# A change to a kernel

A Trainium2 kernel in raw Bass. Each change is traced through the code before it is run; then its result is given, and at the end why.

## The inputs

From the reference program:

~~~python
kernel_name = 'mk_gnn_ffn_d1_gnn_r32_2f77c2'
~~~

The reference program's inputs, by name, type and shape:

~~~text
x: float32 [3125, 256]
src: int32 [53125]
dst: int32 [53125]
edge_weight: float32 [53125]
L0_gnn_weight: float32 [256, 256]
L0_gnn_bias: float32 [256]
L0_ffn_Wg: float32 [256, 8]
L0_ffn_bg: float32 [8]
L0_ffn_W1: float32 [8, 256, 1024]
L0_ffn_b1: float32 [8, 1024]
L0_ffn_W2: float32 [8, 1024, 256]
L0_ffn_b2: float32 [8, 256]
~~~

## The kernel

This version passes the check below. Parts that the changes do not touch are left out, as marked.

~~~python
import concourse.bass as bass
# ... lines 2 to 8 stand in the diff
    def mark(self, ins):
        self.n += 1
        ins.then_inc(self.sem, 1)
        return self.n
    def need(self, n):
        self.eng.wait_ge(self.sem, n)
    def own(self, ins):
        self.need(self.mark(ins))
class EdgeSems:
    def __init__(self, sem, name, ring):
        self.idx = sem(f"s_{name}_idx")
        self.window = sem(f"s_{name}_window")
        self.used = sem(f"s_{name}_used")
# ... lines 22 to 25 left out
        self.index, self.first, self.blocks, self.nodes = index, first_block * rows, blocks, blocks * rows
        self.a, self.z = first_block, first_block + blocks
class NodeSet:
    def __init__(self, index, chunks, nodes_up_to, tile):
        self.index, self.chunks = index, chunks
        self.last = chunks[-1]
        self.room = index + -(-nodes_up_to // tile)
class ChunkSems:
    def __init__(self, sem, chunks):
        self.x = [sem(f"s_chunk_x{c.index}") for c in chunks]
        self.stored = [sem(f"s_stored{c.index}") for c in chunks]
        self.sent = [sem(f"s_sent{c.index}") for c in chunks]
# ... lines 38 to 42 left out
class TileSems:
    def __init__(self, sem, halves):
# ... lines 45 to 48 left out
        self.result, self.biased, self.weighed, self.stored, self.ready = (
            sem(f"s_{n}") for n in ("result", "biased", "weighed", "stored", "ready"))
        self.added = [sem(f"s_added{h}") for h in range(halves)]
def gnn_moe_layer(nc, x, src, dst, edge_w, w_gnn, b_gnn, w_gate, b_gate, w1, b1, w2, b2, out):
    f32, f32r, i32 = mybir.dt.float32, mybir.dt.float32r, mybir.dt.int32
    ACT, ALU, AX = mybir.ActivationFunctionType, mybir.AluOpType, mybir.AxisListType
    N, D = x.shape
    E = src.shape[0]
    X = w_gate.shape[1]
    H = w1.shape[2]
    KD, KH = D // 128, H // 128
    EPS = 1e-5
    NEG = -3.0e38
    P, NB, CB = 125, 25, 5
# ... lines 63 to 65 left out
    T = 256
    TH = T // 128
    NQ = KH // 2
    SC = 1024
    STEPS = KD * H // SC
    assert PAD_ROWS == 2 * T and KD * H == KH * D
    GT, WIN, NR = 4, 48, 8
    GE = GT * 128
    NG = -(-E // GE)
    NP = NG // 2
    RING = NR * GT
    QUADS = NG // NR
    assert NP * 2 == NG and QUADS * NR == NG
    LAST = E - (NG - 1) * GE
# ... lines 80 to 82 left out
    CHUNKS, SETS = [], []
    for blocks in CHUNK_BLOCKS:
        a = len(CHUNKS)
        for n in blocks:
            CHUNKS.append(Chunk(len(CHUNKS), CHUNKS[-1].z if CHUNKS else 0, n, P))
        SETS.append(NodeSet(len(SETS), CHUNKS[a:], CHUNKS[-1].z * P, T))
    L0 = len(CHUNK_BLOCKS[0])
    CM = max(c.blocks for c in CHUNKS)
    STILL = len(SETS) - 1
    NV = STILL * X
    ROOM = SETS[-1].room
    TPE = ROOM - STILL
    MAX_TILES = NV + X + (2 * N - X) // T
    NT = MAX_TILES + 2
    AHEAD = NV - 1
    NTR = NT - AHEAD
    assert CHUNKS[-1].z == NB
    MORE = 369
    COMPLETE = [-(-((c.first + c.nodes) * E // N + MORE) // (2 * GE)) for c in CHUNKS[:-1]] + [NP]
    def pairs_beside(c):
        return c.blocks + 1 if c.index < L0 - 1 else 1
# ... lines 104 to 123 stand in the diff
    for v, e in enumerate(VISITS):
        still = v >= X and v % X < 2
        LOADS.append(LOADS[v - 1 - 2 * (v % X)] if still else max(LOADS, default=-1) + 1)
    WEIGHTS = [VISITS[LOADS.index(n)] for n in range(max(LOADS) + 1)]
    def is_new(v):
        return 2 <= v < len(VISITS) and LOADS[v] not in LOADS[:v]
    SPLIT_AT = {1 + n: (n // (2 * STEPS), 1 + n // STEPS % 2, n % STEPS) for n in range(4 * STEPS)}
    assert max(SPLIT_AT) < COMPLETE[0] and len(SPLIT_AT) == X
    WIDE = D + 3
    xn_d = nc.dram_tensor("xn_d", (N, D), f32, kind="Internal").ap()
    y_d = nc.dram_tensor("y_d", ((X * ROOM + 1) * T, WIDE), f32, kind="Internal").ap()
    r_d = nc.dram_tensor("r_d", ((AHEAD) * T, D), f32, kind="Internal").ap()
# ... lines 136 to 142 left out
    EDGE_ROWS = ((0, 96), (96, NG - 1))
    with ExitStack() as ctx:
        def sb(name, shape, dt=f32, stack=ctx):
            return stack.enter_context(nc.sbuf_tensor(name, shape, dt))
# ... lines 147 to 156 left out
        fill = sb("fill", [128, TH, WIDE])
# ... lines 158 to 160 left out
        slot_ph = sb("slot_ph", [128, TH])
        pad_i = sb("pad_i", [128, TH], i32)
        node_row = sb("node_row", [128, NB])
        chunk_end = sb("chunk_end", [1, len(CHUNKS) - 1])
        bias_bc = sb("bias_bc", [128, D])
        bg_bc = sb("bg_bc", [128, X])
        wg_sb = sb("wg_sb", [128, KD, X])
        wn_sb = sb("wn_sb", [128, KD, D])
        b1_in = sb("b1_in", [X * KH, 128])
        b1_t = sb("b1_t", [128, X * KH])
        b2_bc = sb("b2_bc", [128, X, D])
# ... lines 172 to 180 left out
        idx_ring = sb("idx_ring", [128, RING], i32)
        G = sb("G", [128, RING, D])
        S = sb("S", [128, RING, WIN])
        xr = sb("xr", [P, 2, CM, D])
# ... lines 185 to 203 left out
        trow_i, expert_i = sb("trow_i", [1, NTR], i32), sb("expert_i", [1, NTR], i32)
        first_i, end_i = sb("first_i", [1, X], i32), sb("end_i", [1, X], i32)
        slot_tab = sb("slot_tab", [128, NT, TH])
        add_i = sb("add_i", [128, TH], i32)
        def weight_parts(k):
            with ExitStack() as under:
                raw = [sb(f"w1_raw_{k}", [128, KD, H], f32, under), sb(f"w2_raw_{k}", [128, KH, D], f32, under)]
            w1_lo, w2_lo = sb(f"w1_lo_{k}", [128, KD, H], f32r), sb(f"w2_lo_{k}", [128, KH, D], f32r)
            w1_hi, w2_hi = sb(f"w1_hi_{k}", [128, KD, H], f32r), sb(f"w2_hi_{k}", [128, KH, D], f32r)
# ... lines 213 to 216 left out
        with ExitStack() as early:
            x_sb = sb("x_sb", [P, NB, D], f32, early)
            xn_sb = sb("xn_sb", [P, NB, D], f32, early)
            e_int, xe_int = (sb(n, [NG, GE], i32, early) for n in ("e_int", "xe_int"))
            e_f, xe_f, we_f, rel_f = (sb(n, [NG, GE], f32, early) for n in ("e_f", "xe_f", "we_f", "rel_f"))
            base_f = sb("base_f", [NG, 4], f32, early)
        parts.append(weight_parts(1))
        hf = sb("hf", [128, 2, 2, T])
        h_hi = sb("h_hi", [128, KH, T], f32r)
        h_lo = sb("h_lo", [128, KH, T], f32r)
# ... lines 227 to 233 stand in the diff
        ps_h = pb("ps_h", [128, 2, 512])
        ps_o = pb("ps_o", [128, 512])
        ps_g = pb("ps_g", [128, 512])
        ps_y = pb("ps_y", [128, 512])
        ps_m = pb("ps_m", [128, 512])
        ps_agg = pb("ps_agg", [128, 2, 512])
        ps_b1 = ps_m[:, 256:256 + X * KH]
        places = (ps_m[:, 0:256], ps_m[:, 256:512], ps_y[:, 0:256], ps_y[:, 256:512])
        assert D == 256 and CM <= len(places)
# ... lines 243 to 247 left out
        s_fill = [sem(f"s_fill{s.index}") for s in SETS]
        s_old, s_old_i = [sem(f"s_old{n}") for n in range(len(OLD))], [sem(f"s_old_i{n}") for n in range(len(OLD))]
        s_old_added, s_pads = sem("s_old_added"), sem("s_pads")
# ... lines 251 to 257 left out
        pre, main = EdgeSems(sem, "pre", NR), EdgeSems(sem, "main", NR)
        ch = ChunkSems(sem, CHUNKS)
        q = TileSems(sem, TH)
# ... lines 261 to 275 left out
        def fill_rows(eng, s, e):
            a = SETS[s.index - 1].room if s.index else 0
            tiles = s.room - a + (s is SETS[-1] and e == X - 1)
            row = (e * ROOM + a) * T
            rows = y_d[row:row + tiles * T, :].rearrange("(a h p) d -> h p a d", p=128, h=TH)
            for h in range(TH):
                eng.dma_start(rows[h, :, :, :], fill[:, h, :].unsqueeze(1).to_broadcast(
                    [128, tiles, WIDE])).then_inc(s_fill[s.index], 16)
        def bounds(eng, e):
            first = eng.value_load(first_i[0:1, e:e + 1], min_val=1, max_val=MAX_TILES - 1 - AHEAD)
            end = eng.value_load(end_i[0:1, e:e + 1], min_val=2, max_val=MAX_TILES - AHEAD)
# ... lines 287 to 301 left out
        def _(sp):
# ... lines 303 to 322 left out
            def store_x1(c):
                sp.wait_ge(ch.y, c.z)
                for a, z in SPANS:
                    sp.dma_start(of_chunk(out, c)[a:z, :, :],
                                 xr[a:z, c.index % 2, 0:c.blocks, :]).then_inc(ch.stored[c.index], 16)
            load_x(CHUNKS[0])
            load_x(CHUNKS[1])
            sp.wait_ge(s_const, 1)
            sp.dma_start(out[N + T:N + 2 * T, :].rearrange("(h p) d -> p h d", p=128), fill[:, :, 0:D]).then_inc(s_pads, 16)
# ... lines 332 to 335 left out
            sp.dma_start(b2_bc[:, :, :], b2.partition_broadcast(128)).then_inc(s_b2, 16)
            def fill_paced(s, e):
                sp.wait_ge(main.used, RING + 2 * FILL_AT[s.index][e] * GT)
                fill_rows(sp, s, e)
            for e in range(X):
                fill_paced(SETS[0], e)
            for c in SETS[0].chunks:
                if c.index:
                    sp.wait_ge(ch.stored[c.index - 1], 32)
                    load_x(CHUNKS[c.index + 1])
                store_x1(c)
                if c.index < L0 - 1:
                    for e in range(4 * c.index, 4 * c.index + 4):
                        fill_paced(SETS[1], e)
            sp.wait_ge(ch.stored[L0 - 1], 32)
            load_x(CHUNKS[L0 + 1])
            def load_tile(row):
                sp.dma_start(yg[:, :, :], y_d[row, :].rearrange("(h p) d -> p h d", p=128)).then_inc(q.tile_in, 16)
            def tile_row(r):
                return sp.value_load(trow_i[0:1, bass.ds(r, 1)], min_val=0, max_val=X * ROOM) * T
            def rows_sent(s):
                for c in s.chunks:
                    sp.wait_ge(ch.sent[c.index], 32 * c.blocks)
            def first_rows(v):
                row = (VISITS[v] * ROOM + v // X) * T
                return slice(row, row + T)
            def place_free(n):
                sp.wait_ge(q.tile_t, n + 1)
                sp.wait_ge(q.meta, n * 4 + 3)
# ... lines 365 to 371 stand in the diff
                                 r_d[v * T:(v + 1) * T, :].rearrange("(h p) d -> p h d", p=128)).then_inc(s_old[n], 16)
            rows_sent(SETS[0])
            load_tile(first_rows(0))
            place_free(0)
            load_tile(first_rows(1))
            for v in range(NV):
                if v in RANK_AT:
                    store_x1(RANK_AT[v])
                if v - 1 in RANK_AT and RANK_AT[v - 1].index + 2 < len(CHUNKS):
                    sp.wait_ge(ch.stored[RANK_AT[v - 1].index], 32)
                    load_x(CHUNKS[RANK_AT[v - 1].index + 2])
                if v < X:
                    fill_rows(sp, SETS[2], v)
                new_sweep = (v + 2) % X == 0
# ... lines 386 to 397 stand in the diff
                    load_tile(first_rows(v + 2))
            sp.wait_ge(q.route, 1)
            row = tile_row(2)
            place_free(NV)
            load_tile(bass.ds(row, T))
            sp.wait_ge(q.stored, NV * 16)
            load_old(1)
            for e in SWEEP[STILL]:
                first, end = bounds(sp, e)
                with sp.Fori(first, end) as r:
                    row = tile_row(r + 2)
                    place_free(r + AHEAD + 1)
                    load_tile(bass.ds(row, T))
            sp.wait_ge(q.tile_in, (end + AHEAD + 2) * 16)
            sp.sem_inc(s_over, 1)
            for done in ch.stored:
                sp.wait_ge(done, 32)
        @block.gpsimd
        def _(pool):
            own = Order(pool, s_pool).own
            def ramp(to, pattern, base=0, step=0):
                own(pool.iota(to, pattern, base=base, channel_multiplier=step, allow_small_or_imprecise_dtypes=True))
            pool.memset(we_f[:, :], 0.0).then_inc(s_edge_zero, 1)
            own(pool.memset(ident[:, :], 0.0))
            own(pool.affine_select(out=ident[:, :], in_=ident[:, :], compare_op=ALU.not_equal, fill=1.0,
                                   base=0, pattern=[[-1, 128]], channel_multiplier=1))
            pool.sem_inc(s_ident, 1)
            own(pool.memset(ones[:, :], 1.0))
            own(pool.affine_select(out=tri[:, :], in_=ones[:, :], compare_op=ALU.is_gt, fill=0.0,
# ... lines 427 to 432 left out
            ramp(slot_ph[:, :], [[128, TH]], step=1)
            ramp(pad_i[:, :], [[128, TH]], base=N, step=1)
            ramp(room_row[:, :], [[ROOM * T, X]])
            ramp(run[:, :], [[ROOM * T, X]])
            ramp(room_tile[:, :], [[ROOM, X]], base=STILL)
            for k in range(STILL):
                a = SWEEP[k]
                ramp(slot_tab[:, k * X:(k + 1) * X, :], [[(a[1] - a[0]) * ROOM * T, X], [128, TH]],
                     base=(a[0] * ROOM + k) * T, step=1)
            for c in CHUNKS:
                ramp(node_row[:, c.a:c.z], [[1, c.blocks]], base=c.first, step=c.blocks)
            own(pool.memset(fill[:, :, :], 0.0))
            for h in range(TH):
# ... lines 446 to 454 left out
            pool.sem_inc(s_const, 1)
            pool.wait_ge(s_tables, 1)
            n_pre = pool.value_load(before_i[0:1, 0:1], min_val=0, max_val=NWIN)
            pool.wait_ge(s_xn_rows, 32 * NC)
            with pool.If(n_pre):
                with pool.Fori(0, n_pre) as ps:
                    with pool.Fori(0, QUADS) as i:
                        for h in range(RING // 2):
                            pool.wait_ge(pre.idx, (ps * QUADS + i) * (RING // 2) + h + 1)
                            pool.sem_inc(s_go, 1)
                            for k in (2 * h, 2 * h + 1):
                                pool.indirect_dma_start(G[:, k, :], None, xn_d,
                                                        bass.IndirectOffsetOnAxis(idx_ring[:, k:k + 1], 0)).then_inc(pre.gathered[k // GT], 16)
                pool.wait_ge(pre.acc, n_pre * NG + 2)
            pool.sem_inc(s_go, 1)
            def gather_pairs(a, z):
                for n in range(2 * a, 2 * z):
                    for c in range(GT):
                        k = n % NR * GT + c
                        if n >= NR:
                            pool.wait_ge(main.used, n * GT + c + 1)
                        pool.indirect_dma_start(G[:, k, :], None, xn_d,
                                                bass.IndirectOffsetOnAxis(src_t[:, n, c:c + 1], 0)).then_inc(main.gathered[n % NR], 16)
            def send(c):
                s = next(s for s in SETS if c in s.chunks)
                pool.wait_ge(ch.pos, c.index + 1)
                if c is s.chunks[0]:
                    pool.wait_ge(s_fill[s.index], 16 * X * TH)
                pool.sem_inc(s_go, 1)
                for b in range(c.blocks):
                    for j in range(2):
                        pool.indirect_dma_start(y_d, bass.IndirectOffsetOnAxis(pos_i[:, j, c.a + b:c.a + b + 1], 0),
                                                yr[:, c.index % 2, b, :], None).then_inc(ch.sent[c.index], 16)
            def add_old(n, tiles):
                pool.wait_ge(s_old[n], 16 * len([v for tiles in OLD[n] for v in tiles]))
                pool.wait_ge(s_old_i[n], 1)
                pool.wait_ge(s_old_added, 16 * TH * sum(map(len, olds)))
                for v in tiles:
                    for h in range(TH):
                        pool.indirect_dma_start(out, bass.IndirectOffsetOnAxis(old_i[:, v, h:h + 1], 0),
                                                G[:, v * TH + h, :], None, compute_op=ALU.add).then_inc(s_old_added, 16)
# ... lines 496 to 519 stand in the diff
            pool.wait_ge(q.route, 1)
            for i, e in enumerate(SWEEP[STILL]):
                first, end = bounds(pool, e)
                for h in range(TH):
                    pool.wait_ge(q.added[h], first * 16)
                pool.sem_inc(s_go, 1)
                if i in OLD_AT:
                    add_old(1, OLD_AT[i])
                pool.wait_ge(s_old_added, 16 * TH * sum(map(len, olds)))
                with pool.Fori(first, end) as r:
                    add_tile(r - 1)
            add_tile(end - 1)
            for h in range(TH):
                pool.wait_ge(q.added[h], (end + 1) * 16)
        @block.scalar
        def _(act):
            full = (NG - 1) * GE
            def edge_rows(to, a, done, fill_up):
                rows = a[0:full].rearrange("(g j) -> g j", j=GE)
                for first, last in EDGE_ROWS:
                    act.dma_start(to[first:last, :], rows[first:last, :]).then_inc(done, 16)
                act.dma_start(to[NG - 1:NG, 0:LAST], a[full:E].rearrange("(g j) -> g j", g=1)).then_inc(done, 16)
                if fill_up:
                    act.dma_start(to[NG - 1:NG, LAST:GE],
# ... lines 544 to 569 left out
            with act.If(n_pre):
                with act.Fori(0, n_pre) as ps:
                    with act.Fori(0, QUADS) as i:
                        for h in range(RING // 2):
                            act.wait_ge(pre.used, (ps * QUADS + i) * RING + 2 * h + 2)
                            nc.scalar.activation(idx_ring[:, 2 * h:2 * h + 2],
                                                 src_v[:, bass.ds(i * RING + 2 * h, 2)], ACT.Copy).then_inc(pre.idx, 1)
                act.wait_ge(pre.acc, n_pre * NG + 2)
                act.sem_inc(s_over, 1)
# ... lines 579 to 584 left out
            def normalise(c):
                act.wait_ge(ch.scale, c.index + 1)
                if c.index >= 2:
                    act.wait_ge(ch.sent[c.index - 2], 32 * CHUNKS[c.index - 2].blocks)
# ... lines 589 to 603 left out
            for u in sorted(SPLIT_AT):
                act.wait_ge(main.used, RING + 2 * u * GT)
# ... lines 606 to 611 left out
            def hidden(e, g):
                for j in range(NQ):
                    act.wait_ge(q.hidden, g * NQ + j + 1)
                    act.wait_ge(q.h_split, g * NQ + j + 1)
# ... lines 616 to 619 left out
                    act.wait_ge(q.gelu, (g * NQ + j) * 2 + 6)
# ... lines 621 to 631 left out
            for v in range(NV):
# ... lines 633 to 645 left out
                if is_new(v + 2):
                    act.wait_ge(q.hidden, (v + 1) * NQ)
                    load_raw(act, LOADS[v + 2], 1)
                    act.wait_ge(q.result, v + 1)
                    load_raw(act, LOADS[v + 2], 2)
            act.wait_ge(q.route, 1)
            for i, e in enumerate(SWEEP[STILL]):
                v = NV + i
                first, end = bounds(act, e)
# ... lines 655 to 657 left out
                if is_new(v + 2):
                    act.wait_ge(q.hidden, (end + AHEAD) * NQ)
# ... lines 660 to 662 left out
                if is_new(v + 2):
                    act.wait_ge(q.result, end + AHEAD)
                    load_raw(act, LOADS[v + 2], 2)
        @block.tensor
        def _(pe):
            pe.wait_ge(s_ident, 1)
            banks = (ps_h[:, 0, :], ps_h[:, 1, :], ps_y[:, :])
            for k, rows in enumerate((xe_f, we_f, rel_f)):
# ... lines 671 to 676 left out
                for c in range(GT):
                    last = nc.tensor.transpose(banks[k][:, c * NG:(c + 1) * NG], rows[:, c * 128:(c + 1) * 128],
                                               ident[0:NG, 0:NG])
                last.then_inc(s_cols, 1)
            pe.wait_ge(s_low, 2)
            for k in range(2):
                last = nc.tensor.transpose(ps_m[0:1, k * 128:k * 128 + NG], base_f[:, 2 * k:2 * k + 1], ident[0:NG, 0:NG])
            last.then_inc(s_cols, 1)
# ... lines 685 to 690 left out
            pe.sem_inc(pre.used, RING)
            pe.sem_inc(main.used, RING)
            with pe.If(n_pre):
                with pe.Fori(0, n_pre) as ps:
                    with pe.Fori(0, QUADS) as i:
                        for k in range(RING):
                            if k % GT == 0:
                                pe.wait_ge(pre.acc, (ps * QUADS + i) * NR + k // GT + 1)
                            pe.wait_ge(pre.window, (ps * QUADS + i) * RING + k + 1)
                            pe.wait_ge(pre.gathered[k // GT], (ps * QUADS + i + 1) * 16 * GT)
                            for m in range(KD):
                                last = sum_chunk(pre, k, m, k % GT == 0 and m == 0, k % GT == GT - 1 and m == KD - 1)
                            last.then_inc(pre.used, 1)
                pe.wait_ge(pre.acc, n_pre * NG + 2)
            pe.wait_ge(s_b1, 16)
            nc.tensor.transpose(ps_b1, b1_in[:, :], ident[0:X * KH, 0:X * KH]).then_inc(s_turned, 1)
            def group(u, j):
                n = 2 * u + j
                pe.wait_ge(main.acc, n + 1)
                pe.wait_ge(main.window, n + 1)
                pe.wait_ge(main.gathered[n % NR], (n // NR + 1) * 16 * GT)
                for c in range(GT):
                    k = n % NR * GT + c
                    for m in range(KD):
                        last = sum_chunk(main, k, m, c == 0 and m == 0, c == GT - 1 and m == KD - 1)
                    last.then_inc(main.used, 1)
# ... lines 717 to 728 left out
            def linear(c, b):
                if b == c.a:
                    pe.wait_ge(main.acc, COMPLETE[c.index] * 2 + 2)
                v = acc[:, :, c.first:c.first + c.nodes].rearrange("q k (p b) -> q k b p", b=c.blocks)
                place = take_place(c, b, ch.sum)
                for m in range(KD):
                    last = nc.tensor.matmul(place[0:P, 0:D], v[:, m, b - c.a, :], wn_sb[:, m, :],
                                            start=(m == 0), stop=(m == KD - 1))
                last.then_inc(ch.lin, 1)
            def gate(c, b):
# ... lines 739 to 741 left out
                for m in range(KD):
                    last = nc.tensor.matmul(ps_gate[:, (b - c.a) * X:(b - c.a + 1) * X], yt_sb[:, b % 2, m, :],
                                            wg_sb[:, m, :], start=(m == 0), stop=(m == KD - 1))
                last.then_inc(ch.gate, 1)
            def turn(c, b):
                pe.wait_ge(ch.y, b + 1)
                place = take_place(c, b, ch.yt_sb)
                for m in range(KD):
                    last = nc.tensor.transpose(place[:, m * 128:m * 128 + P],
                                               yr[:, c.index % 2, b - c.a, m * 128:(m + 1) * 128], ident[0:P, 0:P])
                last.then_inc(ch.yt, 1)
# ... lines 753 to 758 left out
            for c in SETS[0].chunks:
# ... lines 760 to 781 left out
                done = u + pairs_beside(c)
            def transpose_tile(n):
                pe.wait_ge(q.tile_in, n * 16 + 16)
                for h in range(TH):
                    for m in range(KD):
                        last = nc.tensor.transpose(ps_y[:, m * T + h * 128:m * T + (h + 1) * 128],
                                                   yg[:, h, m * 128:(m + 1) * 128], ident[:, :])
                last.then_inc(q.tile_t, 1)
            def tile(load, g, beside=lambda step: None, summed=None):
                w1_hi, w1_lo, w2_hi, w2_lo = parts_of(load)
                pe.wait_ge(q.y_split, g + 1)
                for j in range(NQ):
                    pe.wait_ge(q.gelu, (g * NQ + j) * 2 + 2)
                    for m2_ in range(2):
# ... lines 796 to 798 left out
                        for n, (m, a, b) in enumerate(terms):
                            last = nc.tensor.matmul(ps_h[:, j % 2, m2_ * T:(m2_ + 1) * T],
                                                    a[:, m, c * 128:(c + 1) * 128], b[:, m, :],
                                                    start=(n == 0), stop=(n == len(terms) - 1))
                    last.then_inc(q.hidden, 1)
# ... lines 804 to 809 left out
                for j in range(NQ):
                    pe.wait_ge(q.h_split, g * NQ + j + 3)
                    for c in (2 * j, 2 * j + 1):
                        for n, (a, b) in enumerate(((h_hi, w2_hi), (h_hi, w2_lo), (h_lo, w2_hi))):
                            for h in range(TH):
                                last = nc.tensor.matmul(ps_o[:, h * D:(h + 1) * D], a[:, c, h * 128:(h + 1) * 128],
                                                        b[:, c, :], start=(c == 0 and n == 0 and h == 0),
                                                        stop=(c == KH - 1 and n == 2 and h == TH - 1))
                    if j == NQ - 1:
                        last.then_inc(q.result, 1)
                    beside(NQ + j)
# ... lines 821 to 826 stand in the diff
                sums = groups_of(v, group)
                def beside(step):
                    sums()
                    if v in LINEAR_AT:
                        c = LINEAR_AT[v]
                        halves = ([b for b in range(c.a, c.z) if b < c.a + 2], [b for b in range(c.a, c.z) if b >= c.a + 2])
                        if step == 0:
# ... lines 834 to 853 stand in the diff
            pe.wait_ge(q.route, 1)
            for i, e in enumerate(SWEEP[STILL]):
                load = LOADS[NV + i]
                first, end = bounds(pe, e)
                pe.wait_ge(s_split1, STEPS * (load + 1))
                with pe.Fori(first, end) as r:
                    tile(load, r + AHEAD)
        @block.vector
        def _(dve):
# ... lines 863 to 865 left out
            def aggregate(a, z, seen):
                for b in range(a, z):
                    need(seen[b - a])
                    last = mark(V.bn_aggr(mv[:, b, :], bn[:, b, :]))
                need(last)
            def scales(a, z):
                own(V.reciprocal(nwt[:, a:z], sq[:, a:z]))
                own(V.tensor_tensor(nwt[:, a:z], nwt[:, a:z], ve[:, a:z], ALU.mult))
                own(V.tensor_tensor(nwt[:, a:z], nwt[:, a:z], sq[:, a:z], ALU.add))
# ... lines 875 to 877 left out
            def chunk_scales(c):
                a, z = c.a, c.z
                v, r, t, i = ve[:, a:z], nwt[:, a:z], sq[:, a:z], guess[:, a:z]
                own(V.tensor_scalar(v, mv[:, a:z, 1], EPS, None, ALU.add))
                own(V.tensor_scalar(i, v.bitcast(i32), 1, None, ALU.arith_shift_right))
                own(V.tensor_scalar(r.bitcast(i32), i, -1, 0x5f3759df, ALU.mult, ALU.add))
                for n in range(3):
                    own(V.tensor_tensor(t, r, r, ALU.mult))
                    own(V.scalar_tensor_tensor(out=t, in0=t, scalar=0.25 ** n, in1=v, op0=ALU.mult, op1=ALU.mult))
                    own(V.scalar_tensor_tensor(out=r, in0=t, scalar=-3.0, in1=r, op0=ALU.add, op1=ALU.mult))
# ... lines 888 to 890 left out
            def lowest():
# ... lines 892 to 894 left out
                dve.sem_inc(s_low, 1)
                own(V.tensor_reduce(base_f[:, 1:2], e_f[:, :], AX.X, ALU.max))
                own(V.tensor_tensor(base_f[:, 2:3], base_f[:, 1:2], base_f[:, 0:1], ALU.subtract))
                dve.sem_inc(s_low, 1)
# ... lines 899 to 903 left out
            for c in range(NC + 1):
                if c < NC:
# ... lines 906 to 908 left out
                    V.tensor_scalar(ve[:, a:z], mv[:, a:z, 1], EPS, 0.25, ALU.add, ALU.mult).then_inc(s_var, 1)
# ... lines 910 to 932 left out
            dve.sem_inc(s_tables, 1)
# ... lines 934 to 937 left out
            def add(q, base, j):
                to = acc[:, :, bass.ds(base, WIN)]
                V.tensor_tensor(to, to, ps_agg[:, j, 0:KD * WIN].rearrange("q (k w) -> q k w", k=KD),
                                ALU.add).then_inc(q.acc, 1)
            def base_of(n):
                return dve.value_load(base_i[0:1, n], min_val=0, max_val=N)
            dve.sem_inc(pre.acc, 2)
            dve.sem_inc(main.acc, 2)
            n_pre = dve.value_load(before_i[0:1, 0:1], min_val=0, max_val=NWIN)
            with dve.If(n_pre):
                with dve.Fori(0, n_pre) as ps:
                    with dve.Fori(0, QUADS) as i:
                        for k in range(RING):
                            dve.wait_ge(pre.used, (ps * QUADS + i) * RING + k + 1)
                            window(pre, k, bass.ds(i * RING + k, 1))
                        for j in range(NR):
                            base = base_of(bass.ds(i * NR + j, 1))
                            dve.wait_ge(pre.used, (ps * QUADS + i + 1) * RING + (j + 1) * GT)
                            dve.wait_ge(pre.acc, (ps * QUADS + i) * NR + j + 2)
                            add(pre, base, j % 2)
                    V.tensor_scalar(rel_v, rel_v, float(-WIN), None, ALU.add).then_inc(s_next, 1)
                    V.tensor_scalar(base_r[:, :], base_r[:, :], float(WIN), float(N), ALU.add, ALU.min).then_inc(s_next, 1)
# ... lines 960 to 962 left out
                dve.wait_ge(pre.acc, n_pre * NG + 2)
                V.memset(ew_v, 0.0).then_inc(s_next, 1)
                dve.wait_ge(s_next, n_pre * 3 + 1)
                dve.sem_inc(s_over, 1)
# ... lines 967 to 971 left out
            def weigh(n, marked):
                need(marked)
                place = S[:, n % NR * GT:(n % NR + 1) * GT, :]
                V.tensor_tensor(place, place, ew_t[:, n, :].unsqueeze(2).to_broadcast(shape),
                                ALU.mult).then_inc(main.window, 1)
            dve.wait_ge(main.used, RING)
# ... lines 978 to 982 left out
            def group(u, j):
                n = 2 * u + j
                base = base_of(slice(n, n + 1))
                dve.wait_ge(main.used, RING + (n + 1) * GT)
                dve.wait_ge(main.acc, n + 2)
# ... lines 988 to 1007 left out
            def residual_block(c, b):
                dve.wait_ge(ch.lin, both(c, b))
                place = xr[:, c.index % 2, b - c.a, :]
                V.tensor_tensor(place, places[b - c.a][0:P, :], place, ALU.add).then_inc(ch.sum, 1)
# ... lines 1012 to 1019 left out
            def logits(c):
                B = c.blocks
                dve.wait_ge(ch.gate, c.z)
                V.tensor_tensor(lg[:, 0:B, :], ps_gate[:, 0:B * X].rearrange("p (b e) -> p b e", e=X),
                                bg_bc[0:P, :].unsqueeze(1).to_broadcast([P, B, X]), ALU.add).then_inc(ch.logits, 1)
            def choose(c):
# ... lines 1026 to 1044 left out
                V.tensor_tensor(cut(mask), oh[:, 0, 0:B, :], oh[:, 1, 0:B, :], ALU.add).then_inc(ch.mask, 1)
                V.tensor_tensor(cut(dl), cut(m2), cut(m1), ALU.subtract).then_inc(ch.delta, 1)
            def place_rows(c):
                B = c.blocks
                rows = yr[:, c.index % 2, 0:B, :]
                dve.wait_ge(ch.turned, c.index + 1)
                mark(V.tensor_copy(rows[:, :, D], node_row[0:P, c.a:c.z]))
                mark(V.tensor_scalar(rows[:, :, D + 2], th[:, 0:B], -0.5, -0.5, ALU.mult, ALU.add))
                dve.wait_ge(ch.rank, c.index + 1)
                tot = ps_tot[:, 0:B * X].rearrange("p (b e) -> p b e", e=X)
                own(V.tensor_copy(cum[:, 0, :], run[:, :]))
                for b in range(1, B):
                    own(V.tensor_tensor(cum[:, b, :], cum[:, b - 1, :], tot[:, b - 1, :], ALU.add))
                own(V.tensor_tensor(run[:, :], cum[:, B - 1, :], tot[:, B - 1, :], ALU.add))
                own(V.tensor_tensor(slotpos[:, 0:B, :], cum[0:P, 0:B, :],
                                    ps_rank[:, 0:B * X].rearrange("p (b e) -> p b e", e=X), ALU.add))
                own(V.tensor_tensor(prod[:, :, 0:B, :], oh[:, :, 0:B, :],
                                    slotpos[:, 0:B, :].unsqueeze(1).to_broadcast([P, 2, B, X]), ALU.mult))
                own(V.tensor_reduce(pos[:, :, 0:B], prod[:, :, 0:B, :], AX.X, ALU.add))
                own(V.tensor_copy(rows[:, :, D + 1], pos[:, 0, 0:B]))
                own(V.tensor_copy(pos_i[:, :, c.a:c.z], pos[:, :, 0:B]))
                dve.sem_inc(ch.pos, 1)
                for s in SETS[:STILL]:
                    if c is s.last:
                        own(V.scalar_tensor_tensor(out=run[:, :], in0=room_row[:, :], scalar=float((s.index + 1) * T),
                                                   in1=run[:, :], op0=ALU.add, op1=ALU.max))
            def sweep_tables():
                own(V.scalar_tensor_tensor(out=cnt[:, :], in0=room_row[:, :], scalar=-1.0, in1=run[:, :],
                                           op0=ALU.mult, op1=ALU.add))
                own(V.tensor_scalar(cnt[:, :], cnt[:, :], float(-STILL * T), None, ALU.add))
                own(V.tensor_tensor(cmp[:, :, :], thr[:, :, :], cnt[:, :].unsqueeze(2).to_broadcast([128, X, TPE]), ALU.is_lt))
                own(V.tensor_reduce(tl[:, :], cmp[:, :, :], AX.X, ALU.add))
                own(V.tensor_scalar(tl[:, :], tl[:, :], 1.0, None, ALU.max))
                own(V.tensor_copy(scx[0][:, SHX:SHX + X], tl[:, :]))
                cx, step = 0, 1
                while step < X:
                    a, b = scx[cx], scx[1 - cx]
                    own(V.tensor_tensor(b[:, SHX:SHX + X], a[:, SHX:SHX + X], a[:, SHX - step:SHX + X - step], ALU.add))
                    cx, step = 1 - cx, step * 2
                own(V.tensor_scalar(end_f[:, :], scx[cx][:, SHX:SHX + X], 1.0, None, ALU.add))
                own(V.tensor_tensor(first_f[:, :], end_f[:, :], tl[:, :], ALU.subtract))
                own(V.tensor_copy(first_i[:, :], first_f[0:1, :]))
                own(V.tensor_copy(end_i[:, :], end_f[0:1, :]))
                own(V.tensor_tensor(shift[:, :], room_tile[:, :], first_f[:, :], ALU.subtract))
                shape = [128, X, NTR]
                tiles = iota_w[:, 0:NTR].unsqueeze(1).to_broadcast(shape)
                own(V.tensor_tensor(ge1[:, :, :], tiles, first_f[:, :].unsqueeze(2).to_broadcast(shape), ALU.is_ge))
                own(V.tensor_reduce(past[:, :], ge1[:, :, :].rearrange("p e g -> p g e"), AX.X, ALU.add))
                own(V.tensor_scalar(past[:, :], past[:, :], -1.0, 0.0, ALU.add, ALU.max))
                own(V.tensor_copy(expert_i[:, :], past[0:1, :]))
                own(V.tensor_tensor(ge2[:, :, :], tiles, end_f[:, :].unsqueeze(2).to_broadcast(shape), ALU.is_ge))
                own(V.tensor_tensor(ge1[:, :, :], ge1[:, :, :], ge2[:, :, :], ALU.subtract))
                own(V.tensor_tensor(ge1[:, :, :], ge1[:, :, :], shift[:, :].unsqueeze(2).to_broadcast(shape), ALU.mult))
                own(V.tensor_reduce(trow[:, :], ge1[:, :, :].rearrange("p e g -> p g e"), AX.X, ALU.add))
                own(V.tensor_tensor(trow[:, :], trow[:, :], iota_w[:, 0:NTR], ALU.add))
                own(V.tensor_scalar(past[:, :], iota_w[:, 0:NTR], end_f[:, X - 1:X], float(X * ROOM), ALU.is_ge, ALU.mult))
                own(V.tensor_tensor(trow[:, :], trow[:, :], past[:, :], ALU.max))
                own(V.tensor_copy(trow_i[:, :], trow[0:1, :]))
                shape = [128, NT - NV, TH]
                own(V.scalar_tensor_tensor(out=slot_tab[:, NV:NT, :], in0=trow[:, 1:NTR].unsqueeze(2).to_broadcast(shape),
                                           scalar=float(T), in1=slot_ph[:, :].unsqueeze(1).to_broadcast(shape),
                                           op0=ALU.mult, op1=ALU.add))
                dve.sem_inc(q.route, 1)
            done = 0
            for c in SETS[0].chunks:
                u = COMPLETE[c.index]
# ... lines 1111 to 1115 left out
                if c.index < L0 - 1:
# ... lines 1117 to 1125 left out
                    place_rows(c)
                    beside()
                    bias(CHUNKS[c.index + 1])
                else:
# ... lines 1130 to 1136 left out
                    place_rows(c)
                done = u + pairs_beside(c)
            dve.wait_ge(s_b2, 16)
            def tile_marks(n):
                at = bass.ds(n, 1)
                V.tensor_copy(node_tab[:, at, :], yg[:, :, D].unsqueeze(1)).then_inc(q.meta, 1)
                V.tensor_tensor(eq_t[:, at, :], yg[:, :, D + 1].unsqueeze(1), slot_tab[:, at, :],
                                ALU.is_equal).then_inc(q.meta, 1)
                dve.wait_ge(q.meta, n * 4 + 2)
                V.tensor_tensor(s_t[:, at, :], eq_t[:, at, :], yg[:, :, D + 2].unsqueeze(1), ALU.add).then_inc(q.meta, 1)
                dve.wait_ge(q.meta, n * 4 + 3)
                V.scalar_tensor_tensor(out=w_tab[:, at, :], in0=s_t[:, at, :], scalar=-1.0, in1=s_t[:, at, :],
                                       op0=ALU.mult, op1=ALU.max).then_inc(q.meta, 1)
            def tile_low(n):
                dve.wait_ge(q.tile_t, n + 1)
                tile_marks(n)
                dve.wait_ge(q.y_hi, n + 1)
                V.tensor_tensor(flat(y_lo[:, :, :]), ps_y[:, :], flat(y_hi[:, :, :]).bitcast(f32),
                                ALU.subtract).then_inc(q.y_split, 1)
            def hidden_low(g, j):
                js = slice(2 * j, 2 * j + 2)
# ... lines 1158 to 1182 stand in the diff
                own(V.tensor_scalar(s_t[:, b:y, :], node_tab[:, b:y, :], float(N), float(T), ALU.is_ge, ALU.mult))
                own(V.tensor_tensor(old_i[:, b:y, :], s_t[:, b:y, :], node_tab[:, b:y, :], ALU.add))
                dve.sem_inc(s_old_i[n], 1)
            tile_low(0)
            for v in range(NV):
                low = iter([(LOADS[v + 1], which, n) for which in (1, 2) for n in range(STEPS)] if is_new(v + 1) else [])
                def low_step():
                    step = next(low, None)
                    if step is not None:
                        split_low(*step)
                beside = groups_of(v, group)
                seen = []
                for j in range(NQ):
                    hidden_low(v, j)
# ... lines 1197 to 1216 stand in the diff
                    beside()
                    low_step()
                if v < AHEAD:
# ... lines 1220 to 1246 stand in the diff
def kernel(**inputs):
    import numpy as np
    import concourse.bacc as bacc
    from concourse.bass_utils import run_bass_kernel_spmd
    nc = bacc.Bacc("TRN2", target_bir_lowering=False, num_devices=1)
    arrays, args = {}, []
    for name in _INS:
        a = np.ascontiguousarray(inputs[name])
# ... lines 1255 to 1257 left out
    args.append(nc.dram_tensor("result", (nodes + PAD_ROWS, features), mybir.dt.float32, kind="ExternalOutput").ap())
    gnn_moe_layer(nc, *args)
    run = run_bass_kernel_spmd(nc, [arrays], core_ids=[0])
    return run.results[0]["result"][:nodes]
~~~

## The check

Each version is built for the chip and then run in the instruction-level simulator with its race detector on. The run must end, and the outputs must be finite and agree with the reference within bounds. A version can fail by a data race, a semaphore race, a deadlock, NaN or inf, wrong values, a read of memory that it has not written, or a refusal by the build. The simulator fills memory that was never written with NaN and refuses most reads of bytes that still belong to an earlier tile.

## Change 1, to the kernel above

~~~diff
--- before.py
+++ after.py
@@ -2,7 +2,7 @@
 from concourse import mybir
 from contextlib import ExitStack
 PAD_ROWS = 512
-CHUNK_BLOCKS = ((4, 3, 2), (4, 4), (4, 2, 2))
+CHUNK_BLOCKS = ((4, 4, 2), (4, 3), (4, 2, 2))
 class Order:
     def __init__(self, eng, sem):
         self.eng, self.sem, self.n = eng, sem, 0
@@ -104,20 +104,20 @@
     U0 = COMPLETE[L0 - 1] + pairs_beside(CHUNKS[L0 - 1])
     for c, d in zip(SETS[0].chunks, SETS[0].chunks[1:]):
         assert COMPLETE[c.index] + pairs_beside(c) <= COMPLETE[d.index]
-    PAIRS_AT = (3, 3, 3, 3, 3, 2, 2, 2, 2, 3, 2, 2, 1, 0, 0, 0)
+    PAIRS_AT = (3, 3, 4, 3, 2, 2, 2, 2, 2, 2, 1, 2, 1, 0, 0, 0)
     HEAD_U = [U0 + sum(PAIRS_AT[:v]) for v in range(NV + 1)]
     assert HEAD_U[NV] == NP
-    LINEAR_AT = {v: CHUNKS[L0 + n] for n, v in enumerate((3, 5, 9, 11, 13))}
+    LINEAR_AT = {v: CHUNKS[L0 + n] for n, v in enumerate((3, 4, 8, 11, 13))}
     RANK_AT = {v + 1: c for v, c in LINEAR_AT.items()}
     for v, c in LINEAR_AT.items():
         assert HEAD_U[v] >= COMPLETE[c.index]
-    SEND_AT = [COMPLETE[c.index] + pairs_beside(c) + 1 for c in CHUNKS[:L0 - 1]] + [U0]
-    SEND_AT += [min(HEAD_U[v] + 2 + PAIRS_AT[v] // 2, NP) for v in RANK_AT]
+    SEND_AT = [COMPLETE[0] + pairs_beside(CHUNKS[0]) + 2] + [U0 - 1] * (L0 - 2) + [U0 + 1]
+    SEND_AT += [min(HEAD_U[v] + PAIRS_AT[v] // 2 + (3 if c in [s.last for s in SETS] else 4), NP) for v, c in RANK_AT.items()]
     assert sorted(SEND_AT) == SEND_AT and SEND_AT[-1] == NP
     FILL_AT = ([2 + e for e in range(X)], [11 + e for e in range(X)])
-    OLD = ([(7, 8), (6, 9), (5, 10)], [(0,), (1, 14), (2, 13), (3, 12), (4, 11)])
+    OLD = ([(7, 8), (6, 9), (5, 10), (4, 11)], [(0,), (1, 14), (2, 13), (3, 12)])
     OLD_AT = {1 + n: tiles for n, tiles in enumerate(OLD[1])}
-    OLD_SPANS = [[(5, 8), (8, 11)], [(0, 5), (11, AHEAD)]]
+    OLD_SPANS = [[(4, 8), (8, 12)], [(0, 4), (12, AHEAD)]]
     SWEEP = [range(X) if k % 2 == 0 else range(X - 1, -1, -1) for k in range(len(SETS))]
     VISITS = [e for sweep in SWEEP for e in sweep]
     LOADS = []
@@ -227,7 +227,7 @@
         yg = sb("yg", [128, TH, WIDE])
         y_hi = sb("y_hi", [128, KD, T], f32r)
         y_lo = sb("y_lo", [128, KD, T], f32r)
-        ost = sb("ost", [128, TH, D])
+        ost, osw = sb("ost", [128, TH, D]), sb("osw", [128, TH, D])
         ge1, ge2 = (sb(n, [128, X, NTR]) for n in ("ge1", "ge2"))
         eq_t, s_t, w_tab, node_tab = (sb(n, [128, NT, TH]) for n in ("eq_t", "s_t", "w_tab", "node_tab"))
         old_i = sb("old_i", [128, AHEAD, TH], i32)
@@ -365,7 +365,7 @@
             def store_result(v):
                 sp.wait_ge(q.weighed, (v + 1) * TH)
                 sp.dma_start(r_d[v * T:(v + 1) * T, :].rearrange("(h p) d -> p h d", p=128),
-                             ost[:, :, :]).then_inc(q.stored, 16)
+                             osw[:, :, :]).then_inc(q.stored, 16)
             def load_old(n):
                 for v in sorted(v for tiles in OLD[n] for v in tiles):
                     sp.dma_start(G[:, v * TH:(v + 1) * TH, :],
@@ -386,12 +386,12 @@
                 if not new_sweep and v < AHEAD:
                     place_free(v + 1)
                     load_tile(first_rows(v + 2))
+                if HEAD_U[v] == NP and HEAD_U[v - 1] < NP:
+                    sp.wait_ge(main.used, RING + NG * GT)
+                    sp.wait_ge(q.stored, v * 16)
+                    load_old(0)
                 if v < AHEAD:
                     store_result(v)
-                if HEAD_U[v] == NP and HEAD_U[v - 1] < NP:
-                    sp.wait_ge(main.used, RING + NG * GT)
-                    sp.wait_ge(q.stored, (v + 1) * 16)
-                    load_old(0)
                 if new_sweep:
                     rows_sent(SETS[(v + 2) // X])
                     place_free(v + 1)
@@ -496,24 +496,27 @@
                 olds.append(tiles)
             olds = []
             def add_tile(r):
-                pool.wait_ge(q.ready, (r + 1) * (TH + 1))
+                pool.wait_ge(q.ready, (r + 2) * (TH + 1))
                 pool.sem_inc(s_go, 1)
                 for h in range(TH):
                     pool.indirect_dma_start(out, bass.IndirectOffsetOnAxis(add_i[:, h:h + 1], 0),
-                                            ost[:, h, :], None, compute_op=ALU.add).then_inc(q.added[h], 16)
+                                            osw[:, h, :], None, compute_op=ALU.add).then_inc(q.added[h], 16)
             for c, a, z in zip(CHUNKS, [0] + SEND_AT, SEND_AT):
                 gather_pairs(a, z)
+                if c is CHUNKS[-1]:
+                    for h in range(TH):
+                        pool.indirect_dma_start(out, bass.IndirectOffsetOnAxis(pad_i[:, h:h + 1], 0),
+                                                fill[:, h, 0:D], None).then_inc(q.added[h], 16)
+                    pool.wait_ge(s_pads, 16)
+                    for s in SETS[:STILL]:
+                        for d in s.chunks:
+                            pool.wait_ge(ch.stored[d.index], 32)
+                    for h in range(TH):
+                        pool.wait_ge(q.added[h], 16)
+                    for tiles in OLD[0][:2]:
+                        add_old(0, tiles)
                 send(c)
-            for h in range(TH):
-                pool.indirect_dma_start(out, bass.IndirectOffsetOnAxis(pad_i[:, h:h + 1], 0),
-                                        fill[:, h, 0:D], None).then_inc(q.added[h], 16)
-            pool.wait_ge(s_pads, 16)
-            for s in SETS[:STILL]:
-                for c in s.chunks:
-                    pool.wait_ge(ch.stored[c.index], 32)
-            for h in range(TH):
-                pool.wait_ge(q.added[h], 16)
-            for tiles in OLD[0]:
+            for tiles in OLD[0][2:]:
                 add_old(0, tiles)
             for c in SETS[STILL].chunks:
                 pool.wait_ge(ch.stored[c.index], 32)
@@ -821,6 +824,7 @@
             transpose_tile(0)
             pe.sem_inc(q.biased, 1)
             pe.sem_inc(q.stored, 16)
+            pe.sem_inc(q.ready, TH + 1)
             pe.sem_inc(q.gelu, 4)
             pe.sem_inc(q.h_split, 2)
             for v in range(NV):
@@ -834,20 +838,21 @@
                             pe.wait_ge(main.acc, HEAD_U[v] * 2 + 2)
                             for b in range(c.a, c.z):
                                 linear(c, b)
-                        if step == NQ + 1:
+                        late = NQ + 1 if halves[1] else NQ + 2
+                        if step == late:
                             for b in halves[0]:
                                 turn(c, b)
-                        if step == NQ + 2:
+                        if step == late + 1:
                             if halves[1]:
                                 pe.wait_ge(q.y_split, v + 2)
                             for b in halves[1]:
                                 turn(c, b)
                             for b in halves[0]:
                                 gate(c, b)
-                        if step == NQ + 3:
+                        if step == late + 2:
                             for b in halves[1]:
                                 gate(c, b)
-                    if v in RANK_AT and step == 2:
+                    if v in RANK_AT and step == 1:
                         rank(RANK_AT[v])
                 pe.wait_ge(s_split1, STEPS * (LOADS[v] + 1))
                 tile(LOADS[v], v, beside, LINEAR_AT.get(v))
@@ -1158,25 +1163,31 @@
                 dve.wait_ge(q.h_hi, g * NQ + j + 1)
                 V.tensor_tensor(h_lo[:, js, :], hf[:, j % 2, :, :], h_hi[:, js, :].bitcast(f32),
                                 ALU.subtract).then_inc(q.h_split, 1)
-            def bias_and_weigh(g, b2_row, weighed):
+            def with_bias(b2_row):
                 V.tensor_tensor(ost[:, :, :], ps_o[:, :].rearrange("p (h d) -> p h d", h=TH), b2_row.to_broadcast([128, TH, D]), ALU.add).then_inc(q.biased, 1)
+            def weigh_tile(g, weighed):
                 dve.wait_ge(q.meta, g * 4 + 4)
                 dve.wait_ge(q.biased, g + 2)
                 for h in range(TH):
-                    V.tensor_scalar(ost[:, h, :], ost[:, h, :], w_tab[:, bass.ds(g, 1), h], None,
+                    V.tensor_scalar(osw[:, h, :], ost[:, h, :], w_tab[:, bass.ds(g, 1), h], None,
                                     ALU.mult).then_inc(weighed, 1)
             def results_to_store(v):
                 dve.wait_ge(q.result, v + 1)
+                if v:
+                    dve.wait_ge(q.weighed, v * TH)
+                with_bias(b2_bc[:, VISITS[v]:VISITS[v] + 1, :])
                 dve.wait_ge(q.stored, (v + 1) * 16)
-                bias_and_weigh(v, b2_bc[:, VISITS[v]:VISITS[v] + 1, :], q.weighed)
+                weigh_tile(v, q.weighed)
+            def results_in(r):
+                e = dve.value_load(expert_i[0:1, bass.ds(r, 1)], min_val=0, max_val=X - 1)
+                dve.wait_ge(q.result, r + NV)
+                dve.wait_ge(q.ready, (r + 1) * (TH + 1))
+                with_bias(b2_bc[:, bass.ds(e, 1), :])
             def results_to_add(r):
-                g = r + AHEAD
-                e = dve.value_load(expert_i[0:1, bass.ds(r, 1)], min_val=0, max_val=X - 1)
-                dve.wait_ge(q.result, g + 1)
                 for h in range(TH):
                     dve.wait_ge(q.added[h], (r + 1) * 16)
-                V.tensor_copy(add_i[:, :], node_tab[:, bass.ds(g, 1), :].rearrange("p a h -> p (a h)")).then_inc(q.ready, 1)
-                bias_and_weigh(g, b2_bc[:, bass.ds(e, 1), :], q.ready)
+                V.tensor_copy(add_i[:, :], node_tab[:, bass.ds(r + AHEAD, 1), :].rearrange("p a h -> p (a h)")).then_inc(q.ready, 1)
+                weigh_tile(r + AHEAD, q.ready)
             def old_nodes(n):
                 (a, z), (b, y) = OLD_SPANS[n]
                 mark(V.tensor_copy(old_i[:, a:z, :], node_tab[:, a:z, :]))
@@ -1197,20 +1208,22 @@
                     if j == 0 and v in RANK_AT:
                         logits(RANK_AT[v])
                         choose(RANK_AT[v])
+                    if j == 1 and v == NV - 1:
+                        sweep_tables()
                     beside()
                     if v in LINEAR_AT:
                         c = LINEAR_AT[v]
                         for b in range(c.a, c.z):
                             if min(b - c.a, 2) == j:
                                 seen.append(residual_block(c, b))
+                if v in RANK_AT:
+                    place_rows(RANK_AT[v])
                 tile_low(v + 1)
                 if v == OLD_SPANS[0][1][1]:
                     old_nodes(0)
                 if v in LINEAR_AT:
                     aggregate(LINEAR_AT[v].a, LINEAR_AT[v].z, seen)
                     chunk_scales(LINEAR_AT[v])
-                if v in RANK_AT:
-                    place_rows(RANK_AT[v])
                 beside()
                 low_step()
                 for j in range(NQ - 2):
@@ -1220,27 +1233,28 @@
                     results_to_store(v)
                 beside()
                 low_step()
-                if v in RANK_AT and RANK_AT[v] is CHUNKS[-1]:
-                    sweep_tables()
                 if v + 1 in LINEAR_AT:
                     bias(LINEAR_AT[v + 1])
             dve.wait_ge(q.meta, NV * 4)
             old_nodes(1)
             dve.wait_ge(q.stored, NV * 16)
+            dve.wait_ge(q.weighed, AHEAD * TH)
             for i, e in enumerate(SWEEP[STILL]):
                 v = NV + i
                 first, end = bounds(dve, e)
                 with dve.Fori(first, end) as r:
                     g = r + AHEAD
                     hidden_low(g, 0)
-                    results_to_add(r - 1)
+                    results_in(r - 1)
                     for j in range(1, NQ):
                         hidden_low(g, j)
                     tile_low(g + 1)
+                    results_to_add(r - 1)
                 if is_new(v + 1):
                     for which in (1, 2):
                         for n in range(STEPS):
                             split_low(LOADS[v + 1], which, n)
+            results_in(end - 1)
             results_to_add(end - 1)
 _INS = ["x", "src", "dst", "edge_weight", "L0_gnn_weight", "L0_gnn_bias", "L0_ffn_Wg", "L0_ffn_bg",
         "L0_ffn_W1", "L0_ffn_b1", "L0_ffn_W2", "L0_ffn_b2"]
~~~

### Trace

1. The hunks, in order.
   - `CHUNK_BLOCKS`: blocks per chunk become 4,4,2 | 4,3 | 4,2,2.
   - `PAIRS_AT`, `LINEAR_AT`, `SEND_AT`, `OLD`, `OLD_SPANS`: the schedule tables.
   - New SBUF tile `osw`, [128, TH, D].
   - `store_result` reads `osw`. `load_old(0)` moves ahead of `store_result` and waits `q.stored` at `v * 16`.
   - `add_tile` waits `(r + 2) * (TH + 1)` and reads `osw`. The pad zeroing and two `add_old(0, ..)` move before the last `send`.
   - PE adds `q.ready += TH + 1`. Turn and gate steps use `late`, and rank moves to step 1.
   - DVE splits bias from weighing, moves `place_rows` before `tile_low`, moves `sweep_tables` to v=15 j=1, and reorders the last loop.

2. Sizes. N = 25·125 = 3125. `len(SPLIT_AT) == X` and 16 entries of `PAIRS_AT` give X=8, STEPS=2, NV=16, AHEAD=15, and H=1024, NQ=4. The old table sums to 31, `MORE` is 369, and NG is a multiple of 8 between 98 and 128. Only NG=104, NP=52 fits, with E in about 53020..53248. E=53125 (17 per node) fits and is used below.
   - Chunk ends z are 4,8,10,14,17,21,23,25.
   - COMPLETE is 9,17,22,30,36,44,49,52.
   - U0 = 22+1 = 23, and the new pairs sum to 29, so 23+29 = 52 holds.
   - Stage asserts: 9+5 ≤ 17, 17+5 ≤ 22, and 8 < 9. All hold.
   - Rooms are 5, 10, 15 as before.

3. HEAD_U is 23,26,29,33,36,38,40,42,44,46,48,49,51,52,52,52,52. The linear asserts read 33≥30, 36≥36, 44≥44, 49≥49, 52≥52. SEND_AT is 16,22,24,41,42,51,52,52: sorted and ending at NP. No assert refuses the build.

4. Can a send starve the gathers? `main.used` starts at 32, so gathering pair z needs z−4 pairs summed.
   - c0: 16 gathered needs 12 summed. `pos` of c0 comes in its own stage, where PE goes to 14.
   - c1: 22 needs 18, and its stage runs 17 to 22.
   - c2: 24 needs 20, and its stage ends at 23.
   - c3: 41 needs 37, inside v=4 (36→38), where its `pos` is produced.
   - c4: 42 needs 38, and `pos` comes in v=5. PE needs pairs below 40 there.
   - c5: 51 needs 47, inside v=9.

   `rows_sent(SETS[1])` falls at v=6, after both ranks. No cycle follows.

5. x buffers. SP stores c3 at v=4, c4 at v=5, and loads c5 at v=5, c6 at v=6, c7 at v=10. Their `bias` calls fall at the ends of v=7, 10, 12. Each load is preceded by `sp.wait_ge(ch.stored[..], 32)` for the same parity, so reuse is ordered.

6. New overlap: at v=4, c4 is in `LINEAR_AT` and c3 is in `RANK_AT`, which the old table never had. Can `gate(c4)` write the gate/rank PSUM area while DVE reads `ps_tot` and `ps_rank` for c3? The Trainium skill's PSUM page makes any two engines on one bank and quadrant a collision. `gate(c4)` needs c4's turned rows. `turn` waits `ch.y`, and `normalise` waits `ch.scale`, which DVE raises in `chunk_scales(c4)`. The new order runs `place_rows(RANK_AT[v])` first, and its PSUM reads are wrapped in `own`. The chain DVE→ACT→PE therefore orders them. The next `choose` (c4, v=5) follows `dve.wait_ge(ch.rank, c.index + 1)` on c3, so the masks are free too.

7. Does rank at step 1 deadlock? PE waits for c3's mask from DVE at j=0. DVE reaches it after `hidden_low(4, 0)`, which needs only hidden quarter 0, issued before step 0. `logits` waits `ch.gate`, finished in v=3. `place_rows` waits `ch.turned` from ACT; the order of that activation against `normalise` in ACT's v loop stands in lines 633 to 645, left out. The printed waits make no cycle.

8. `late`: c4 and c5 have a second half, with turns at steps 5 and 6 and gates at 6 and 7. c6 and c7 have two blocks, with turn at 6 and gate at 7; the step 8 that never comes would handle an empty half. The turn into `ps_y` keeps `pe.wait_ge(q.y_split, v + 2)`.

9. `ost`/`osw`, static part. `results_to_store(v)` overwrites `ost` after `q.weighed >= v*TH`, so the previous weighing has read it. It overwrites `osw` after `q.stored >= (v+1)*16`, which is the initial 16 plus v stores. SP reads `osw` after `(v+1)*TH`. v=0: 16, 2. v=14: 240, 30. Exact.

10. Dynamic part. `results_in(0)` waits result 16 (tile 15) and ready 3, met by PE's increment. DVE's own increments come only after that wait, so the mixture is ordered. The added `q.weighed, AHEAD * TH` = 30 frees `ost`; `q.stored` 256 = 16+15·16 frees `osw`. `results_to_add(0)` waits added 16, the pad writes. It raises ready to 6, which `add_tile(0)` wants. r=1: `results_in` waits 6, add waits 32, `add_tile` wants 9. Last: 3+3·end equals `(end + 1) * 3`. `add_i` and `osw` are rewritten only after `q.added`. The old `tile_low`, now before the weighing, needs no add, so no cycle.

11. `load_old(0)` runs at v=13 and waits `q.stored` 208 = stores 0..11. Store 12 is already issued on the same semaphore, and the DMA page warns that a later DMA's increments can fill an earlier wait. Is 208 ambiguous? Store 12 waits for weighing 12, which itself waited `q.stored >= 208` on DVE. Store 12 therefore begins only after 208 is genuine. OLD[0] covers tiles 4..11, all within it. G slots 8..23 are free by `main.used` full. OLD[1] uses slots 0..7 and 24..29, disjoint.

12. `old_nodes(0)` runs at v=12 after `tile_low(13)`; tile 11's marks are waited for inside later `tile_marks`. Pairs (4,11) and (3,12) are the same expert in two sweeps, so nodes are distinct; the second span shifts pads by T.

13. Pool's moved block precedes `send(c7)`. It needs SP's load at v=13, `s_old_i[0]` at v=12 and stored c0..c4, which cover every node of those tiles. SP first needs c7's rows at v=14, after its load. `q.added` still starts with the pads' 16, and `q.added` plus `s_pads` are waited for before the adds.

14. `sweep_tables` at v=15 j=1: `run` is final after c7 at v=14. `slot_tab[:, NV:NT]` is written before `tile_low(16)` in the same iteration. SP, PE, ACT and Pool wait `q.route` only after their v loops.

15. `osw` costs 2·256·4 = 2048 bytes per partition; the total cannot be formed. Chunk 1's edge bound is 17·1024 = 17408 against a mean of 17000, a wide margin for random destinations.

16. No fault is met in the printed lines. The riskiest new access is `gate(c4)` in PSUM beside c3's rank reads, closed by `place_rows` preceding `chunk_scales`. What remains is the unseen ACT order and the space total. The forecast is a pass.

Verdict before the run: it passes the check (chance of passing: 83 in 100).

### Result

The version passed the check. It also gave the right result on a Trainium2 chip.

## Why change 1 passed

A near version failed with a data race:

~~~text
RaceCondition: Single-core race (core 0)
WRITE(ost) without proper synchronization with prior op READ(ost) which is DVE instruction #1111, but this WRITE is only synchronized with DVE instructions through #1109.
Prior Instruction I-14341 : DVE TensorScalarPtr out=[dt.float32@osw_set:[[512, 128], [1, 256]]] in=[dt.float32@ost_set:[[512, 128], [1, 256]], dt.float32@w_tab_set:R[DVE_tmp_14342][[100, 128], [2, 1]]] op0=AluOpType.mult reverse0=False op1=AluOpType.bypass reverse1=False apply_transpose=False is_tensor_scalar_addr=False is_scalar_tensor_tensor=False is_tensor_tensor_scan=False negate_second_output=False  update:S[s_ready]++1
[cut]
~~~

From that version to this one:

~~~diff
--- before.py
+++ after.py
@@ -497,5 +497,5 @@
             olds = []
             def add_tile(r):
-                pool.wait_ge(q.ready, (r + 1) * (TH + 1))
+                pool.wait_ge(q.ready, (r + 2) * (TH + 1))
                 pool.sem_inc(s_go, 1)
                 for h in range(TH):
@@ -825,4 +825,5 @@
             pe.sem_inc(q.biased, 1)
             pe.sem_inc(q.stored, 16)
+            pe.sem_inc(q.ready, TH + 1)
             pe.sem_inc(q.gelu, 4)
             pe.sem_inc(q.h_split, 2)
@@ -1173,4 +1174,6 @@
             def results_to_store(v):
                 dve.wait_ge(q.result, v + 1)
+                if v:
+                    dve.wait_ge(q.weighed, v * TH)
                 with_bias(b2_bc[:, VISITS[v]:VISITS[v] + 1, :])
                 dve.wait_ge(q.stored, (v + 1) * 16)
@@ -1179,4 +1182,5 @@
                 e = dve.value_load(expert_i[0:1, bass.ds(r, 1)], min_val=0, max_val=X - 1)
                 dve.wait_ge(q.result, r + NV)
+                dve.wait_ge(q.ready, (r + 1) * (TH + 1))
                 with_bias(b2_bc[:, bass.ds(e, 1), :])
             def results_to_add(r):
@@ -1235,4 +1239,5 @@
             old_nodes(1)
             dve.wait_ge(q.stored, NV * 16)
+            dve.wait_ge(q.weighed, AHEAD * TH)
             for i, e in enumerate(SWEEP[STILL]):
                 v = NV + i
~~~

The easiest place to break is the reuse of `ost` in the runtime loop. `weigh_tile` reads `ost` into `osw`, and the next `with_bias` overwrites `ost` on the same engine.

The message decides the rule: the checker does not accept DVE issue order as ordering this write after that read. Its READ is a `TensorScalarPtr` from `ost` to `osw` with `update:S[s_ready]++1`, so it is a weighing from `results_to_add`. The WRITE is not printed in full, but after a weighing that raises `q.ready` the only code that writes `ost` is the next `with_bias` in `results_in`.

This version puts `dve.wait_ge(q.ready, (r + 1) * (TH + 1))` before that write. With TH = 2, the PE's `pe.sem_inc(q.ready, TH + 1)` meets the first wait at 3. Weighing r raises `q.ready` to 3(r+2), which is the next wait and also `add_tile`'s new `(r + 2) * (TH + 1)`.

The kernel before the change weighed `ost` in place. Its `results_to_add` waited `q.added` before writing the bias, and Pool added only after `q.ready`, so the previous weighing was ordered through Pool. Splitting the buffer let the bias run ahead of `q.added`, which removed that protection.

The Trainium skill warns of same-engine read-after-write, and no chip run of the near version is shown.

The trace in hindsight. The forecast was right. Step 10 decided it: it counted `q.ready` as 3, 6, 9 and the last value as `(end + 1) * 3`, matching the waits in `results_in` and `add_tile`; step 9 closed the static tiles. Step 8 leaves out c3, whose four blocks also have a second half, and in step 14 Pool's wait for `q.route` follows its loop over chunks, since Pool has no v loop. Step 16 names the PSUM gate and rank as riskiest; the near version's run shows a failure at `ost`, which step 10 had closed. Step 7 left the order on ACT to omitted lines, and step 15 could not form the space total and assumed random destinations. The pass settles that the build finds room, and that the check's run ends with right values for its inputs.

To carry over. When an in-place tile is split into two buffers so that the first stage can run earlier, check that the first buffer's next write is ordered after its last reader by a wait or an explicit drain, even on one engine, and recount every wait on a semaphore given an initial increment.
